# A change to a kernel

A Trainium2 kernel in raw Bass. Each change is traced through the code before it is run; then its result is given, and at the end why.

## The inputs

From the reference program:

~~~python
kernel_name = 'mk_gnn_resnorm_d4_gnn_r32_f0b73e'
~~~

The reference program's inputs, by name, type and shape:

~~~text
x: float32 [3125, 128]
src: int32 [100000]
dst: int32 [100000]
edge_attr_32: float32 [100000, 32]
edge_type_9: int32 [100000]
edge_weight: float32 [100000]
L0_gnn_W1: float32 [128, 128]
L0_gnn_b1: float32 [128]
L0_gnn_W2: float32 [128, 128]
L0_gnn_b2: float32 [128]
L1_gnn_Wq: float32 [128, 128]
L1_gnn_bq: float32 [128]
L1_gnn_Wk: float32 [128, 128]
L1_gnn_bk: float32 [128]
L1_gnn_Wv: float32 [128, 128]
L1_gnn_bv: float32 [128]
L1_gnn_We: float32 [32, 128]
L1_gnn_Wskip: float32 [128, 128]
L1_gnn_bskip: float32 [128]
L1_gnn_W1: float32 [128, 128]
L1_gnn_b1: float32 [128]
L1_gnn_W2: float32 [128, 128]
L1_gnn_b2: float32 [128]
L3_gnn_weights: float32 [3, 18, 128, 128]
L3_gnn_biases: float32 [3, 18, 128]
~~~

## The kernel

This version passes the check below. Parts that the changes do not touch are left out, as marked.

~~~python
from contextlib import ExitStack
import numpy as np
import concourse.bass as bass
from concourse import mybir
ALU = mybir.AluOpType
ACT = mybir.ActivationFunctionType
F32 = mybir.dt.float32
I32 = mybir.dt.int32
U16 = mybir.dt.uint16
BF16 = mybir.dt.bfloat16
AX = mybir.AxisListType
P = 128
D = 128
N = 3125
E = 100000
BLOCKS = -(-N // P)
ROWS = BLOCKS * P
TILES = -(-E // P)
EDGES = TILES * P
PAD_NODE = ROWS - 1
CHUNK = 5
CHUNKS = BLOCKS // CHUNK
CW = CHUNK * D
PAIRS = TILES + BLOCKS - 1
GROUP = 8
ROUNDS = -(-PAIRS // (2 * GROUP))
PAIRS_PAD = ROUNDS * 2 * GROUP
PAIR_BLOCKS = -(-PAIRS_PAD // P)
PAIR_COLS = PAIR_BLOCKS * P
HEADS = 4
HEAD = D // HEADS
EDGE_DIM = 32
# ... lines 33 to 38 stand in the diff
CHUNK_W = 4
REGIONS = 4
SPLITS = -(-WINDOWS // CHUNK_W)
REGION = CHUNK_W * 2 * P
KEYS = NODES * BLOCKS
W_WAYS = 4
W_GROUPS = -(-(TILES + WINDOWS - 1) // GROUP)
# ... lines 46 to 54 left out
BANK = 512
assert PAIRS_PAD % 24 == 0 and PAIRS_PAD + 2 * GROUP <= PAIR_COLS and BLOCKS % CHUNK == 0 and TILES % (2 * SCAT) == 0
assert ROWS % NODES == 0 and KEYS <= P and SPLITS % REGIONS == 0 and REGIONS * REGION <= 8 * BANK and CHUNK_W * (REGIONS - 1) >= GROUP
class Memory:
    spent = []
    def __init__(self, nc, stack):
        self.nc, self.stack = nc, stack
    @classmethod
    def clear(cls, nc):
        nc.clear_and_free_semaphores(cls.spent)
        nc.all_engine_barrier()
        cls.spent = []
    def sb(self, name, shape, dt=F32):
        return self.stack.enter_context(self.nc.sbuf_tensor(name, shape, dt))
    def sem(self, name):
        s = self.nc.alloc_semaphore(name)
        Memory.spent.append(s)
        return s
class Chain:
    def __init__(self, eng, sem, start=0):
        self.eng, self.sem, self.start, self.n = eng, sem, start, 0
    def __call__(self, ins):
        self.n += 1
        ins.then_inc(self.sem, 1)
        self.eng.wait_ge(self.sem, self.start + self.n)
def pairs_of(ps, half, width):
    return [ps[:, (half * GROUP // 2 + j // 2) * BANK + (j % 2) * (BANK // 2):][:, 0:width] for j in range(GROUP)]
def load_and_record(nc, S, dram, w):
    with ExitStack() as stack:
# ... lines 84 to 90 left out
        filled, loaded, placed = m.sem("filled"), m.sem("loaded"), m.sem("placed")
        consts, packed, counted, summed, flagged = (m.sem(n) for n in (
            "consts", "packed", "counted", "fall_sum", "flagged"))
        order, moved = m.sem("rec_order"), S["attr_moved"]
        blank, raw_in, in_place, turned, kept = m.sem("w_blank"), m.sem("raw_in"), S["w_in_place"], m.sem("w_turned"), m.sem("w_kept")
        listed, located = m.sem("listed"), m.sem("located")
        full = E // TILES
        rest = E - full * TILES
        even = full - full % 16
# ... lines 100 to 184 left out
            link(dve.tensor_tensor(falls[:, :], raw["dst"][:, :], raw["next"][:, :], ALU.is_gt))
            dve.tensor_reduce(nfall[:, :], falls[:, :], AX.X, ALU.add).then_inc(counted, 1)
            dve.wait_ge(summed, 1)
            link(dve.tensor_copy(flag_f[:, :], S["ps"][0:1, 0:1]))
# ... lines 189 to 202 left out
def sort_by_key(nc, S, name, field, keys, shift):
    with ExitStack() as stack:
# ... lines 205 to 208 left out
        ones = m.sb(name + "_one", [P, TILES])
# ... lines 210 to 214 left out
        first = m.sb(name + "_first", [P, 1])
        ranked, prefixed, order, again = (m.sem(name + n) for n in ("_ranked", "_prefixed", "_order", "_again"))
        rv = S["rec"][:, :].rearrange("p (c r) -> p c r", r=REC)
        STEPS = 5
# ... lines 219 to 236 left out
                step(dve.tensor_tensor(first[:, :], S["ps"][:, 0:1], total[:, :], ALU.add))
                step(dve.tensor_tensor(total[:, :], S["ps"][:, 1:2], total[:, :], ALU.add))
# ... lines 239 to 252 left out
def scatter_records(nc, S, name, target, attr_from=None, attr_to=None):
    with ExitStack() as stack:
# ... lines 255 to 260 left out
        fetched = [m.sem(f"{name}_fetched{h}") for h in range(2)]
# ... lines 262 to 265 left out
        def _(pool):
            def one_round(i, again):
                for h in range(2):
# ... lines 269 to 280 left out
                    for j in range(h * SCAT, (h + 1) * SCAT):
# ... lines 282 to 284 left out
                        if attr_from is not None:
                            pool.indirect_dma_start(
                                out=attr_to, out_offset=bass.IndirectOffsetOnAxis(ap=place[:, j:j + 1], axis=0),
                                in_=feats[:, j * EDGE_DIM:(j + 1) * EDGE_DIM], in_offset=None).then_inc(sent[h], 16)
# ... lines 289 to 293 left out
        if attr_from is not None:
# ... lines 295 to 299 left out
            def _(sp):
                sp.wait_ge(aside, 16)
                whole = attr_from.rearrange("(p c) d -> p c d", p=P)
                def one_round(i, again):
                    for h in range(2):
                        if again:
                            sp.wait_ge(sent[h], i * per)
                        sp.dma_start(feats[:, h * SCAT * EDGE_DIM:(h + 1) * SCAT * EDGE_DIM].rearrange("p (c d) -> p c d", d=EDGE_DIM),
                                     whole[:, bass.ds(i * (2 * SCAT) + h * SCAT, SCAT), :]).then_inc(fetched[h], 16)
# ... lines 309 to 311 left out
def store_records(nc, S, dram, name, reload=False):
    with ExitStack() as stack:
        moved = Memory(nc, stack).sem(name + "_moved")
        block = stack.enter_context(nc.Block())
        @block.sync
        def _(sp):
            table = dram["rec_by_dst"].rearrange("(p c) r -> p (c r)", p=P)
            ends = (S["rec"][:, :], table) if reload else (table, S["rec"][:, :])
            sp.dma_start(*ends).then_inc(moved, 16)
            if not reload:
# ... lines 322 to 329 stand in the diff
    return first, first + RECORD_PARTS[stage]
class Stair:
    def __init__(self, m, S, name, per, pair_blocks, outputs, stored=False):
        self.name, self.per, self.blocks, self.outputs, self.stored = name, per, pair_blocks, outputs, stored
        self.windows = per != P
        self.cols = pair_blocks * P
        self.steps_of = 2 * pair_blocks + SPLIT_BLOCKS if self.windows else 3 * pair_blocks
        self.rows = m.sb(name + "_rows", [P, pair_blocks, P * REC])
        self.fields = self.rows[:, :, :].rearrange("p b (e r) -> p b e r", r=REC)
        self.nodes = m.sb(name + "_nodes", [P, self.cols]) if stored else None
        self.high_i = m.sb(name + "_highi", [P, self.cols], I32) if self.windows else None
        self.high = m.sb(name + "_high", [P, self.cols]) if self.windows else None
        self.climb = m.sb(name + "_climb", [P, TILES])
        self.pair = m.sb(name + "_pair", [P, pair_blocks])
        self.limit = m.sb(name + "_limit", [P, pair_blocks])
        self.count = m.sb(name + "_count", [P, pair_blocks + SPLIT_BLOCKS])
        self.tile = m.sb(name + "_tile", [P, pair_blocks])
        self.tile_i = m.sb(name + "_tilei", [P, pair_blocks], I32)
        self.blk = m.sb(name + "_blk", [P, pair_blocks])
        self.base = m.sb(name + "_base", [P, pair_blocks])
        self.held = m.sb(name + "_held", [P, pair_blocks])
        self.held_i = m.sb(name + "_heldi", [P, pair_blocks + SPLIT_BLOCKS], I32)
        self.part_i = m.sb(name + "_parti", [P, pair_blocks], I32)
        self.split = m.sb(name + "_split", [P, SPLIT_BLOCKS]) if self.windows else None
        self.columns = m.sb(name + "_columns", [P, self.steps_of])
        self.turned_columns = m.sb(name + "_rowsteps", [self.steps_of, P], I32)
def index_stage(nc, S, dram, tag, node_field, records, specs, send=None):
    with ExitStack() as stack:
# ... lines 358 to 360 left out
        wide = m.sb(tag + "_wide", [P, 2, widest])
        firsts = m.sb(tag + "_firsts", [1, TILES])
        below = m.sb(tag + "_below", [P, TILES])
        ready, fetched, spread, tiled, stepped, flipped, listed = (m.sem(tag + n) for n in (
            "_iota", "_fetched", "_spread", "_tiled", "_stepped", "_flipped", "_listed"))
        got = [m.sem(f"{tag}_got{k}") for k in range(len(stairs))]
        order, built, turned, kept, filed, saved = (m.sem(tag + n) for n in (
            "_order", "_built", "_turned", "_kept", "_filed", "_saved"))
        outputs = [(s, array, what) for s in stairs for array, what in s.outputs]
# ... lines 370 to 374 left out
        def _(pool):
            for s in stairs:
                pool.iota(s.climb[:, :], pattern=[[s.per, TILES]], base=0, channel_multiplier=0,
                          allow_small_or_imprecise_dtypes=True).then_inc(ready, 1)
                pool.iota(s.limit[:, :], pattern=[[s.per * P, s.blocks]], base=s.per, channel_multiplier=s.per,
                          allow_small_or_imprecise_dtypes=True).then_inc(ready, 1)
                pool.iota(s.pair[:, :], pattern=[[P, s.blocks]], base=0, channel_multiplier=1,
                          allow_small_or_imprecise_dtypes=True).then_inc(ready, 1)
# ... lines 383 to 418 left out
        def _(dve):
            link = Chain(dve, order)
            def climb_of(s, k):
                blocks = s.blocks
                if s.windows:
                    link(dve.tensor_scalar_mul(s.held[:, 0:SPLIT_BLOCKS], s.split[:, :], float(s.per)))
                    for c in range(SPLIT_BLOCKS):
                        link(dve.tensor_scalar(below[:, :], S["ps"][:, 0:TILES], s.held[:, c:c + 1], 0.0, ALU.is_lt, ALU.add,
                                               accum_out=s.count[:, blocks + c:blocks + c + 1]))
                link(dve.tensor_tensor(s.climb[:, :], s.climb[:, :], S["ps"][:, 0:TILES], ALU.add))
                for c in range(blocks):
                    link(dve.tensor_scalar(below[:, :], s.climb[:, :], s.limit[:, c:c + 1], 0.0, ALU.is_lt, ALU.add,
                                           accum_out=s.count[:, c:c + 1]))
# ... lines 432 to 436 left out
                steps, held_i, count = s.columns, s.held_i, s.count
# ... lines 438 to 454 left out
                dve.engine_nop().then_inc(stepped, 1)
            dve.wait_ge(spread, 1)
            dve.wait_ge(ready, iotas)
            for k, s in enumerate(stairs):
                climb_of(s, k)
            for k, s in enumerate(stairs):
                dve.wait_ge(flipped, k + 1)
                dve.tensor_copy(s.turned_columns[:, :], S["ps"][0:s.steps_of, (3 + 4 * k) * BANK:(3 + 4 * k) * BANK + P]).then_inc(listed, 1)
            n = 0
            for k, s in enumerate(stairs):
                dve.wait_ge(got[k], 16 * s.blocks)
# ... lines 466 to 472 left out
                for array, what in s.outputs:
                    w = wide[:, n % 2, 0:s.cols].rearrange("p (b e) -> p b e", e=P)
                    if n >= 2:
                        dve.wait_ge(turned, n - 1)
                        if s.stored and n - 2 == sum(len(t.outputs) for t in stairs[:k]):
                            dve.wait_ge(saved, 32)
                    if what == "local":
                        link(dve.tensor_tensor(w, f[:, :, :, node_field], spread_base, ALU.subtract))
# ... lines 481 to 490 stand in the diff
                        link(dve.tensor_tensor(w, f[:, :, :, node_field], spread_base, ALU.subtract))
                        link(dve.scalar_tensor_tensor(w, w, float(BLOCKS), hv, ALU.mult, ALU.add))
                    elif what == "weight":
                        link(dve.tensor_copy(w, f[:, :, :, 3]))
                    if what == "local" and s.stored:
                        link(dve.tensor_copy(s.nodes[:, :].rearrange("p (b e) -> p b e", e=P), f[:, :, :, node_field]))
                    dve.engine_nop().then_inc(built, 1)
                    n += 1
            dve.wait_ge(listed, len(stairs))
        @block.tensor
        def _(pe):
            pe.wait_ge(fetched, 32)
# ... lines 503 to 505 left out
            last.then_inc(spread, 1)
            for k, s in enumerate(stairs):
                pe.wait_ge(stepped, k + 1)
                pe.transpose(S["ps"][0:s.steps_of, (3 + 4 * k) * BANK:(3 + 4 * k) * BANK + P], s.columns[:, :], S["ident"][:, :]).then_inc(flipped, 1)
            pe.wait_ge(listed, len(stairs))
            for n, (s, array, what) in enumerate(outputs):
                pe.wait_ge(built, n + 1)
                if n >= 2:
                    pe.wait_ge(kept, n - 1)
                for c in range(s.blocks):
                    last = pe.transpose(turn_of(n, s.cols)[:, c * P:(c + 1) * P], wide[:, n % 2, c * P:(c + 1) * P], S["ident"][:, :])
                last.then_inc(turned, 1)
        @block.scalar
        def _(act):
            for n, (s, array, what) in enumerate(outputs):
                act.wait_ge(turned, n + 1)
                act.activation(array[:, :], turn_of(n, s.cols), ACT.Copy).then_inc(kept, 1)
            act.wait_ge(kept, len(outputs))
def sort_by_block(nc, S):
    DIGITS = ((0, 12, 4096.0), (32, 6, 64.0), (64, 0, 1.0))
    ROWS3 = 96
    PIECES = [(lo, min(lo + BANK, TILES)) for lo in range(0, TILES, BANK)]
    with ExitStack() as stack:
# ... lines 529 to 536 left out
        ones = m.sb("sb_ones", [ROWS3, TILES])
        column = m.sb("sb_column", [ROWS3, TILES])
        through = m.sb("sb_through", [ROWS3, TILES])
        first = m.sb("sb_first", [ROWS3, 1])
        before = m.sb("sb_before", [ROWS3, 1])
# ... lines 542 to 544 left out
        order, ready, marked, added, asked, told, split, spread, ranked, chose = (m.sem("sb_" + n) for n in (
            "order", "ready", "marked", "added", "asked", "told", "split", "spread", "ranked", "chose"))
        rv = S["rec"][:, :].rearrange("p (c r) -> p c r", r=REC)
        ps = S["ps"]
# ... lines 549 to 566 left out
                dve.tensor_scalar_mul(digit_of[lo:lo + 32, :], S["ident"][lo:lo + 32, lo:lo + BLOCKS], value).then_inc(ready, 1)
# ... lines 568 to 617 left out
def send_records(pool, S, dram, stage):
    first, last = part_of(stage)
    for c in range(first, last):
        pool.indirect_dma_start(out=dram["rec_by_src"], out_offset=bass.IndirectOffsetOnAxis(ap=S["pos"][:, c:c + 1], axis=0),
                                in_=S["rec"][:, c * REC:(c + 1) * REC], in_offset=None).then_inc(S["sent"], 16)
    if last == TILES:
        pool.wait_ge(S["sent"], 16 * TILES)
def link_nodes(nc, S, dram):
    WHOLE, REST = divmod(W_GROUPS, W_WAYS)
    MAIN = KEYS // 16 * 16
    with ExitStack() as stack:
# ... lines 629 to 634 left out
        heated = [m.sem(f"ln_heated{q}") for q in range(W_WAYS)]
        evicted, saved = ([m.sem(f"ln_{n}{r}") for r in range(REGIONS)] for n in ("evicted", "saved"))
        ps, steps = S["ps"], S["win_steps"]
# ... lines 638 to 661 left out
        def _(pe):
            pe.wait_ge(blank, 2)
            pe.sem_inc(paired, W_WAYS)
            def group(i, q):
# ... lines 666 to 670 left out
                pe.wait_ge(heated[q], i * 2 + 2)
# ... lines 672 to 682 left out
        def _(act):
            act.wait_ge(blank, 2)
            act.sem_inc(cleared, REGIONS)
            for r in range(REGIONS):
                act.sem_inc(saved[r], 64)
            with act.Fori(0, SPLITS // REGIONS) as i:
                for r in range(REGIONS):
# ... lines 690 to 692 left out
                    act.wait_ge(saved[r], (i + 1) * 64)
                    act.nop(nofuse=True)
                    act.activation(out[0:KEYS, r, :], ps[0:KEYS, r * REGION:(r + 1) * REGION], ACT.Copy).then_inc(evicted[r], 1)
                    act.wait_ge(evicted[r], i + 1)
                    act.activation(ps[0:KEYS, r * REGION:(r + 1) * REGION], zero[0:KEYS, :], ACT.Copy).then_inc(cleared, 1)
        @block.sync
        def _(sp):
            with sp.Fori(0, SPLITS // REGIONS) as i:
                for r in range(REGIONS):
                    sp.wait_ge(evicted[r], i + 1)
                    for lo, hi in ((0, MAIN), (MAIN, KEYS)):
                        for k in range(2):
                            sp.dma_start(dram["linked"][k, bass.ds(i * (REGIONS * CHUNK_W) + r * CHUNK_W, CHUNK_W), lo:hi, :].rearrange("w k s -> k w s"),
# ... lines 706 to 712 stand in the diff
        links = m.sb(tag + "_links", [P, WAYS, ROWS])
        landed = [m.sem(f"{tag}_landed{q}") for q in range(WAYS)]
        degree = m.sb(tag + "_degree", [P, ROWS]) if which == 0 else None
        cleared, summed, copied, counted = (m.sem(f"{tag}_{n}") for n in ("cleared", "summed", "copied", "counted"))
        ps, half = S["ps"], ROWS // 2
        table = dram["linked"][which].rearrange("w (n h) s -> (w n) (h s)", n=NODES)
        block = stack.enter_context(nc.Block())
        def fetch(eng, lo, hi):
            for b in range(BLOCKS):
                if b >= WAYS:
                    eng.wait_ge(summed, b - WAYS + 1)
                    if which == 0:
                        eng.wait_ge(counted, b - WAYS + 1)
                eng.dma_start(links[:, b % WAYS, lo:hi], table[b * P:(b + 1) * P, lo:hi]).then_inc(landed[b % WAYS], 16)
# ... lines 727 to 732 stand in the diff
        @block.tensor
        def _(pe):
            pe.wait_ge(cleared, 1)
            for b in range(BLOCKS):
                pe.wait_ge(landed[b % WAYS], 32 * (b // WAYS + 1))
                for k in range(BLOCKS):
# ... lines 739 to 741 left out
                last.then_inc(summed, 1)
            if which == 0:
# ... lines 744 to 747 left out
                last.then_inc(summed, 1)
            pe.wait_ge(summed, BLOCKS + (which == 0))
        @block.vector
        def _(dve):
            dve.memset(ps[:, :], 0.0).then_inc(cleared, 1)
            if which == 0:
# ... lines 754 to 760 left out
                dve.wait_ge(summed, BLOCKS + 1)
# ... lines 762 to 765 left out
        def _(pool):
            send_records(pool, S, dram, tag)
def load_columns(nc, S, eng, name, table, start):
    base = table * PAIR_COLS
    limits = [(BLOCKS - 1) * AW, (BLOCKS - 1) * D, (TILES - 1) * P]
    _, values = nc.values_load_multi_w_load_instructions(
# ... lines 772 to 778 stand in the diff
    GROUPS = -(-FIRST // GROUP)
    WHOLE, REST = divmod(GROUPS, WAYS)
    with ExitStack() as stack:
        m = Memory(nc, stack)
        got = m.sb(tag + "_got", [P, WAYS, GROUP, D])
        hot = m.sb(tag + "_hot", [P, WAYS, GROUP, P])
        rows = m.sb(tag + "_rows", [P, SINGLE, GROUP, D])
        landed, summed, heated = ([m.sem(f"{tag}_{n}{q}") for q in range(WAYS)] for n in (
            "landed", "summed", "hot"))
        fetched = [m.sem(f"{tag}_fetched{h}") for h in range(SINGLE)]
# ... lines 789 to 803 stand in the diff
                    for j in range(GROUP):
# ... lines 805 to 811 stand in the diff
        @block.gpsimd
        def _(pool):
            for n in range(GROUPS):
                i, q = divmod(n, WAYS)
                if i:
                    pool.wait_ge(summed[q], i + 1)
                    pool.nop(nofuse=True)
                for j in range(size(n)):
                    c = n * GROUP + j
                    pool.indirect_dma_start(out=got[:, q, j, :], out_offset=None, in_=table,
                                            in_offset=bass.IndirectOffsetOnAxis(ap=index[:, c:c + 1], axis=0)).then_inc(landed[q], 16)
        @block.vector
        def _(dve):
            if fresh:
                dve.memset(ps[:, 0:BLOCKS * D], 0.0).then_inc(cleared, 1)
            dve.tensor_copy(iota[:, :], S["col"][:, :]).then_inc(numbered, 1)
            dve.wait_ge(numbered, 1)
# ... lines 829 to 835 stand in the diff
            for q in range(REST):
                dve.wait_ge(summed[q], WHOLE + 1)
                compare(q, start_of(WHOLE, q))
            for h in range(SINGLE):
                q = REST + h
                dve.wait_ge(summed[q], WHOLE + 1)
                compare(q, FIRST + h * GROUP)
        @block.tensor
        def _(pe):
            for q in range(WAYS):
                pe.sem_inc(summed[q], 1)
            if fresh:
                pe.wait_ge(cleared, 1)
            def add(q, columns, source, pairs=GROUP):
                for j in range(pairs):
                    last = pe.matmul(ps[:, bass.ds(columns[j], width)], hot[:, q, j, :], source[:, j, 0:width],
                                     start=False, stop=True, skip_group_check=True)
                last.then_inc(summed[q], 1)
            def landed_group(i, q, pairs=GROUP):
                columns = load_columns(nc, S, mybir.EngineType.PE, name, 1, start_of(i, q))
# ... lines 856 to 862 stand in the diff
                landed_group(WHOLE, q, size(WHOLE * WAYS + q))
            for h in range(SINGLE):
                q = REST + h
                columns = load_columns(nc, S, mybir.EngineType.PE, name, 1, FIRST + h * GROUP)
                pe.wait_ge(heated[q], WHOLE + 1)
                pe.wait_ge(fetched[h], 16 * P * GROUP)
                add(q, columns, rows[:, h])
            for q in range(REST + SINGLE):
                pe.wait_ge(summed[q], WHOLE + 2)
def layer_norm(dve, link, S, rooted, root_of, t, out_of):
    for b in range(CHUNK):
        last = dve.bn_stats(S["stats"][:, b, :], t[:, b * D:(b + 1) * D])
    link(last)
    dve.nop(nofuse=True)
    for b in range(CHUNK):
        last = dve.bn_aggr(S["moments"][:, b, :], S["stats"][:, b, :])
# ... lines 879 to 883 left out
        last = dve.tensor_scalar(out_of(b), t[:, b * D:(b + 1) * D], S["moments"][:, b, 0:1],
                                 S["rstd"][:, b:b + 1], ALU.subtract, ALU.mult)
    return last
def chunk_of(tensor, i, width=D):
    return tensor[:, bass.ds(i * (CHUNK * width), CHUNK * width)]
def mlp_layer(nc, S, dram, tag, first):
    with ExitStack() as stack:
# ... lines 891 to 901 left out
        averaged, turned, kept, hidden, active, product, biased, gelued, rooted, order, normed = (
            m.sem(f"{tag}_{n}") for n in ("averaged", "turned", "kept", "hidden", "active", "product", "biased",
                                          "gelued", "rooted", "order", "normed"))
        ps, half = S["ps"], CW // 2
# ... lines 906 to 950 left out
            def turn(c):
                if first:
                    pe.wait_ge(averaged, c + 1)
                for b in range(CHUNK):
                    last = pe.transpose(ps[:, b * D:(b + 1) * D], mixed(c)[:, b * D:(b + 1) * D], S["ident"][:, :])
                last.then_inc(turned, 1)
# ... lines 957 to 991 left out
        xs, x_t = m.sb("qkv_xs", [P, CW]), m.sb("qkv_xT", [P, CW])
        kv = m.sb("qkv_kv", [P, CHUNK, 2 * D])
        staged, turned, kept, product, split, saved = (m.sem("qkv_" + n) for n in (
            "staged", "turned", "kept", "product", "split", "saved"))
        ps = S["ps"]
# ... lines 997 to 1039 left out
def scores(nc, S, dram):
    STEP = P // EDGE_DIM
    WAYS = 4
    STEPS = -(-PAIRS // STEP)
    WHOLE, TAIL = divmod(STEPS, WAYS)
# ... lines 1045 to 1053 left out
        landed, featured, placed, turned, kept, heated, product, added, multiplied, scored, saved = (
            [m.sem(f"sc_{n}{h}") for h in range(WAYS)] for n in ("landed", "featured", "placed", "turned",
            "kept", "heated", "product", "added", "multiplied", "scored", "saved"))
        cleared = m.sem("sc_cleared")
        ps = S["ps"]
# ... lines 1059 to 1067 left out
        def turn(q):
            return ps[:, (4 + q % 2) * BANK:(4 + q % 2) * BANK + P]
# ... lines 1070 to 1183 left out
def softmax_maxima(nc, S, dram):
    L = PAIRS_PAD
    HR = HEADS * PAIR_BLOCKS
    with ExitStack() as stack:
        m = Memory(nc, stack)
        turn = m.sb("mx_turn", [P, HR, P])
# ... lines 1190 to 1196 left out
        both = m.sb("mx_both", [P, L])
# ... lines 1198 to 1204 left out
        turned, kept, stored, loaded, order, asked, told, ready, exped, shared, done = (m.sem("mx_" + n) for n in (
            "turned", "kept", "stored", "loaded", "order", "asked", "told", "ready", "exped", "shared", "done"))
        fronted = m.sem("mx_fronted")
        ps = S["ps"]
# ... lines 1209 to 1335 left out
def weigh_values(nc, S, dram):
    WAYS = 6
    GROUPS = -(-PAIRS // GROUP)
    WHOLE, REST = divmod(GROUPS, WAYS)
# ... lines 1340 to 1343 left out
        landed, summed, heated, weighed = ([m.sem(f"wv_{n}{q}") for q in range(WAYS)] for n in ("landed", "summed", "hot", "weighed"))
        cleared, numbered, added = (m.sem("wv_" + n) for n in ("cleared", "numbered", "added"))
        ps = S["ps"]
        iota = ps[:, 7 * BANK:7 * BANK + P]
        block = stack.enter_context(nc.Block())
        def start_of(i, q):
            return i * (WAYS * GROUP) + q * GROUP
# ... lines 1351 to 1409 left out
def residual_norm(nc, S, dram, tag, light, out=None):
    with ExitStack() as stack:
# ... lines 1412 to 1416 left out
        varied, rooted, order, normed, saved = (m.sem(f"{tag}_{n}") for n in ("varied", "rooted", "order", "normed", "saved"))
        block = stack.enter_context(nc.Block())
        @block.vector
        def _(dve):
# ... lines 1421 to 1438 left out
            for b in range(BLOCKS):
                dve.tensor_scalar(x[:, b, :], tv[:, b, :], moments[:, b, 0:1], rstd[:, b:b + 1],
                                  ALU.subtract, ALU.mult).then_inc(normed, 1)
# ... lines 1442 to 1446 left out
        if out is not None:
            @block.sync
            def _(sp):
                whole, cut = (BLOCKS - 1) * P, BLOCKS // 2
                for lo, hi in ((0, cut), (cut, BLOCKS - 1)):
                    sp.wait_ge(normed, hi)
                    sp.dma_start(out[lo * P:hi * P, :].rearrange("(b p) d -> p b d", p=P),
                                 S["x"][:, lo * D:hi * D].rearrange("p (b d) -> p b d", d=D)).then_inc(saved, 16)
# ... lines 1455 to 1531 stand in the diff
    dram = {
        "rec_by_dst": scratch("rec_by_dst", [EDGES, REC]), "rec_by_src": scratch("rec_by_src", [EDGES, REC]),
        "attr": scratch("attr", [EDGES, EDGE_DIM]), "attr_given": scratch("attr_given", [EDGES, EDGE_DIM]),
# ... lines 1535 to 1541 stand in the diff
        m = Memory(nc, stack)
        S = {
            "ident": m.sb("ident", [P, P]), "strict": m.sb("strict", [P, P]), "ones": m.sb("ones", [P, P]),
            "col": m.sb("col", [P, P]), "part": m.sb("part", [P, 1]), "flag": m.sb("flag_i", [1, 1], I32),
            "x": m.sb("x_rows", [P, BLOCKS * D]), "sums": m.sb("sums", [P, BLOCKS * AW]),
            "src_loc": m.sb("src_loc", [P, PAIR_COLS]), "s_msg": m.sb("s_msg", [P, PAIR_COLS], I32),
            "dst_loc": m.sb("dst_loc", [P, PAIR_COLS]), "d_src": m.sb("d_src", [P, PAIR_COLS], I32),
            "d_msg": m.sb("d_msg", [P, PAIR_COLS], I32),
            "src_steps": m.sb("src_steps", [1, 3 * PAIR_COLS], I32), "dst_steps": m.sb("dst_steps", [1, 3 * PAIR_COLS], I32),
# ... lines 1551 to 1554 left out
            "ps": stack.enter_context(nc.psum_tensor("ps", [P, 8 * BANK], F32)),
# ... lines 1556 to 1582 left out
        with ExitStack() as layer:
            a = Memory(nc, layer)
            S["skip"] = a.sb("skip", [P, BLOCKS * D])
            S["alpha"] = a.sb("alpha_cols", [P, HEADS, PAIR_COLS])
            with ExitStack() as early:
                S["q"] = Memory(nc, early).sb("q", [P, BLOCKS * D])
                project(nc, S, dram)
                scores(nc, S, dram)
            softmax_maxima(nc, S, dram)
# ... lines 1592 to 1605 stand in the diff
        "L1_gnn_bskip", "L1_gnn_W1", "L1_gnn_b1", "L1_gnn_W2", "L1_gnn_b2", "L3_gnn_weights", "L3_gnn_biases"]
def kernel(**inputs):
    import numpy as _np
    import concourse.bacc as _bacc
    from concourse import mybir as _mybir
    from concourse.bass_utils import run_bass_kernel_spmd as _run
    nc = _bacc.Bacc("TRN2", target_bir_lowering=False, num_devices=1)
# ... lines 1613 to 1621 left out
~~~

## The check

Each version is built for the chip and then run in the instruction-level simulator with its race detector on. The run must end, and the outputs must be finite and agree with the reference within bounds. A version can fail by a data race, a semaphore race, a deadlock, NaN or inf, wrong values, a read of memory that it has not written, or a refusal by the build. The simulator fills memory that was never written with NaN and refuses most reads of bytes that still belong to an earlier tile.

## Change 1, to the kernel above

~~~diff
--- before.py
+++ after.py
@@ -33,6 +33,9 @@
 AW = D + HEADS
 RELATIONS = 9
 RW = 2 * RELATIONS * D
+HW = RELATIONS * D
+PIECE = 3 * D
+PIECES = HW // PIECE
 REC = 4
 NODES = 5
 WINDOWS = ROWS // NODES
@@ -322,8 +325,8 @@
                 sp.wait_ge(S["attr_moved"], 32)
                 sp.wait_ge(S["w_in_place"], 16 * S["w_parts"])
             sp.wait_ge(moved, 16)
-RECORD_PARTS = {"index": 10, "link": 300, "l0": 70, "m0": 34, "project": 44, "maxima": 90, "weigh": 110, "m1": 40, "l2": 60, "messages": 0}
-RECORD_PARTS["messages"] = TILES - sum(RECORD_PARTS.values())
+RECORD_PARTS = {"index": 10, "link": 300, "l0": 74, "m0": 36, "project": 46, "maxima": 100, "weigh": 110, "m1": 40, "l2": 0}
+RECORD_PARTS["l2"] = TILES - sum(RECORD_PARTS.values())
 def part_of(stage):
     names = list(RECORD_PARTS)
     first = sum(RECORD_PARTS[n] for n in names[:names.index(stage)])
@@ -481,10 +484,7 @@
                     elif what == "source":
                         link(dve.tensor_copy(w, f[:, :, :, 0]))
                     elif what == "message":
-                        link(dve.scalar_tensor_tensor(w, f[:, :, :, 0], float(2 * RELATIONS), f[:, :, :, 2], ALU.mult, ALU.add))
-                    elif what == "back":
-                        link(dve.scalar_tensor_tensor(w, f[:, :, :, 1], float(2 * RELATIONS), f[:, :, :, 2], ALU.mult, ALU.add))
-                        link(dve.tensor_scalar_add(w, w, float(RELATIONS)))
+                        link(dve.scalar_tensor_tensor(w, f[:, :, :, 0], float(RELATIONS), f[:, :, :, 2], ALU.mult, ALU.add))
                     elif what == "low":
                         link(dve.scalar_tensor_tensor(w, hv, -float(P), f[:, :, :, 0], ALU.mult, ALU.add))
                     elif what == "key":
@@ -706,7 +706,7 @@
                                          out[lo:hi, r, :].rearrange("k (w a s) -> k w a s", a=2, s=P)[:, :, k, :]).then_inc(saved[r], 16)
             for r in range(REGIONS):
                 sp.wait_ge(saved[r], 64 * (SPLITS // REGIONS + 1))
-def linked_sum(nc, S, dram, tag, which):
+def linked_sum(nc, S, dram, tag, which, weights=None, biases=None):
     WAYS = 4
     with ExitStack() as stack:
         m = Memory(nc, stack)
@@ -727,6 +727,10 @@
         @block.sync
         def _(sp):
             fetch(sp, 0, half)
+            if weights is not None:
+                last = weights.shape[0] - 1
+                sp.dma_start(S["ms_w"][:, :].rearrange("p (r h) -> p r h", h=D), weights[last].rearrange("r e h -> e r h")).then_inc(S["ms_loaded"], 16)
+                sp.dma_start(S["ms_b"][:, :], biases[last].rearrange("(a r) h -> a (r h)", a=1).to_broadcast([P, RW])).then_inc(S["ms_loaded"], 16)
         @block.scalar
         def _(act):
             fetch(act, half, ROWS)
@@ -772,7 +776,7 @@
         S[name + "_steps"][0:1, bass.ds(start + base, GROUP)], engines=[eng], min_val=0, max_val=limits[table],
         skip_runtime_bounds_check_because="counts of blocks and tiles, capped when they were made")
     return values
-def gather_sum(nc, S, tag, name, table, index, fresh=True):
+def gather_sum(nc, S, dram, tag, name, table, index, fresh=True, back=False):
     width, WAYS = D, 6
     SINGLE = 4
     FIRST = PAIRS - SINGLE * GROUP
@@ -789,15 +793,25 @@
         cleared, numbered = m.sem(tag + "_cleared"), m.sem(tag + "_numbered")
         loc, ps = S[name + "_loc"], S["ps"]
         iota = ps[:, 7 * BANK:7 * BANK + P]
+        if back:
+            y = m.sb(tag + "_y", [P, 2, HW])
+            product, biased = m.sem(tag + "_product"), m.sem(tag + "_biased")
+            saved = [m.sem(f"{tag}_saved{k}") for k in range(2)]
+        areas = (ps[:, BLOCKS * D:BLOCKS * D + PIECE], ps[:, 7 * BANK + P:7 * BANK + P + PIECE])
         block = stack.enter_context(nc.Block())
         def start_of(i, q):
             return i * (WAYS * GROUP) + q * GROUP
         def size(n):
             return min(GROUP, FIRST - n * GROUP)
-        def one_by_one(eng, kind, first):
+        def store(sp, b):
+            sp.wait_ge(biased, 2 + (b + 1) * PIECES)
+            sp.dma_start(dram["y_back"][b * P:(b + 1) * P, :], y[:, b % CHUNK % 2, :]).then_inc(saved[b % CHUNK % 2], 16)
+        def one_by_one(eng, kind, first, stores=()):
             for h in range(first, SINGLE, 2):
                 c = FIRST + h * GROUP
                 for p in range(P):
+                    if h == first and p in stores:
+                        store(eng, stores.index(p))
                     _, wanted = nc.values_load_multi_w_load_instructions(
                         index[p:p + 1, c:c + GROUP], engines=[kind], min_val=0, max_val=table.shape[0] - 1,
                         skip_runtime_bounds_check_because="rows of the table, as the gathers take them")
@@ -805,7 +819,13 @@
                         eng.dma_start(rows[p:p + 1, h, j, :], table[bass.ds(wanted[j], 1), :]).then_inc(fetched[h], 16)
         @block.sync
         def _(sp):
-            one_by_one(sp, mybir.EngineType.SP, 0)
+            if back:
+                for k in range(2):
+                    sp.sem_inc(saved[k], 16)
+            one_by_one(sp, mybir.EngineType.SP, 0, [16 * (b // CHUNK) + 3 * (b % CHUNK) + 6 for b in range(BLOCKS)] if back else ())
+            if back:
+                for k in range(2):
+                    sp.wait_ge(saved[k], 16 * (1 + CHUNKS * ((CHUNK + 1 - k) // 2)))
         @block.scalar
         def _(act):
             one_by_one(act, mybir.EngineType.Activation, 1)
@@ -829,7 +849,23 @@
             def compare(q, start):
                 dve.tensor_tensor(hot[:, q], iota[:, :].unsqueeze(1).to_broadcast([P, GROUP, P]),
                                   loc[:, bass.ds(start, GROUP)].unsqueeze(2).to_broadcast([P, GROUP, P]), ALU.is_equal).then_inc(heated[q], 1)
-            with dve.Fori(0, WHOLE) as i:
+            def bias(i, q):
+                before = i * 3 + q // 2 if q % 2 == 0 else i * 2 + q // 2
+                dve.wait_ge(saved[q % 2], (before + 1) * 16)
+                for k in range(PIECES):
+                    n = q * PIECES + k
+                    dve.wait_ge(product, i * (CHUNK * PIECES) + n + 1)
+                    dve.tensor_tensor(y[:, q % 2, k * PIECE:(k + 1) * PIECE], areas[1] if (q + k) % 2 else areas[0],
+                                      S["ms_b"][:, HW + k * PIECE:HW + (k + 1) * PIECE], ALU.add).then_inc(biased, 1)
+            if back:
+                dve.sem_inc(biased, 2)
+                with dve.Fori(0, CHUNKS) as i:
+                    for q in range(WAYS):
+                        dve.wait_ge(summed[q], i + 1)
+                        compare(q, start_of(i, q))
+                        if q:
+                            bias(i, q - 1)
+            with dve.Fori(CHUNKS if back else 0, WHOLE) as i:
                 for q in range(WAYS):
                     dve.wait_ge(summed[q], i + 1)
                     compare(q, start_of(i, q))
@@ -856,7 +892,18 @@
                 pe.wait_ge(heated[q], i + 1)
                 pe.wait_ge(landed[q], i * (16 * GROUP) + 16 * pairs)
                 add(q, columns, got[:, q], pairs)
-            with pe.Fori(0, WHOLE) as i:
+            def rows_of(i, q):
+                for k in range(PIECES):
+                    n = q * PIECES + k
+                    pe.wait_ge(biased, i * (CHUNK * PIECES) + n + 1)
+                    pe.matmul(areas[1] if (q + k) % 2 else areas[0], S["x_t"][:, i * CW + q * D:i * CW + (q + 1) * D],
+                              S["ms_w"][:, HW + k * PIECE:HW + (k + 1) * PIECE], start=True, stop=True).then_inc(product, 1)
+            for i in range(CHUNKS if back else 0):
+                for q in range(WAYS):
+                    landed_group(i, q)
+                    if q < CHUNK:
+                        rows_of(i, q)
+            with pe.Fori(CHUNKS if back else 0, WHOLE) as i:
                 for q in range(WAYS):
                     landed_group(i, q)
             for q in range(REST):
@@ -1455,77 +1502,149 @@
                 sp.wait_ge(normed, BLOCKS)
                 sp.dma_start(out[whole:N, :], S["x"][0:N - whole, (BLOCKS - 1) * D:]).then_inc(saved, 16)
                 sp.wait_ge(saved, 48)
-def messages(nc, S, dram, weights, biases):
-    PIECES = -(-RW // BANK)
-    BUFS = PIECES
+def messages(nc, S, dram, records):
+    AREAS = 4
+    CLIMB_AT, STEPS_AT, OUTPUTS_AT = 3, 10, 16
     with ExitStack() as stack:
         m = Memory(nc, stack)
-        w = m.sb("ms_w", [P, RW])
-        bias = m.sb("ms_b", [P, RW])
-        xs, x_t = m.sb("ms_xs", [P, CW]), m.sb("ms_xT", [P, CW])
-        y = m.sb("ms_y", [P, 2, RW])
-        loaded, staged, turned, kept, product, biased = (m.sem("ms_" + n) for n in (
-            "loaded", "staged", "turned", "kept", "product", "biased"))
+        y = m.sb("ms_y", [P, 2, HW])
+        s = Stair(m, S, "src", P, PAIR_BLOCKS, None)
+        wide = m.sb("ms_wide", [P, 2, s.cols])
+        firsts = m.sb("ms_firsts", [1, TILES])
+        below = m.sb("ms_below", [P, TILES])
+        turned, kept, product, biased = (m.sem("ms_" + n) for n in ("turned", "kept", "product", "biased"))
         saved = [m.sem(f"ms_saved{k}") for k in range(2)]
+        ready, fetched, spread, tiled, got, stepped, flipped, listed, order, built, flat, placed, filed = (m.sem("ms_" + n) for n in (
+            "ready", "fetched", "spread", "tiled", "got", "stepped", "flipped", "listed", "order", "built", "flat", "placed", "filed"))
         ps = S["ps"]
-        last_layer = weights.shape[0] - 1
+        climbing = ps[:, 6 * BANK:6 * BANK + TILES]
+        flipping = ps[0:s.steps_of, 6 * BANK:6 * BANK + P]
+        flattening = ps[:, 6 * BANK:6 * BANK + s.cols]
+        outputs = (S["src_loc"], S["s_msg"])
+        whole = records.rearrange("(t e) r -> t (e r)", e=P)
         block = stack.enter_context(nc.Block())
+        def area(n):
+            return ps[:, (2 + n % AREAS) * BANK:(2 + n % AREAS) * BANK + PIECE]
         @block.sync
         def _(sp):
-            sp.dma_start(w[:, :].rearrange("p (r h) -> p r h", h=D), weights[last_layer].rearrange("r e h -> e r h")).then_inc(loaded, 16)
-            sp.dma_start(bias[:, :], biases[last_layer].rearrange("(a r) h -> a (r h)", a=1).to_broadcast([P, RW])).then_inc(loaded, 16)
+            even = TILES // 16 * 16
+            starts = whole[:, 0:1]
+            sp.dma_start(firsts[0:1, 0:even].rearrange("o (a b) -> o a b", a=16),
+                         starts[0:even, :].rearrange("(a b) o -> o a b", a=16), allow_slow_non_contiguous=True).then_inc(fetched, 16)
+            sp.dma_start(firsts[0:1, even:TILES], starts[even:TILES, :].rearrange("a o -> o a"),
+                         allow_slow_non_contiguous=True).then_inc(fetched, 16)
+            for b in range(BLOCKS):
+                sp.wait_ge(biased, (b + 1) * PIECES)
+                sp.dma_start(dram["y_forward"][b * P:(b + 1) * P, :], y[:, b % 2, :]).then_inc(saved[b % 2], 16)
+            sp.wait_ge(listed, 1)
+            sp.dma_start(S["src_steps"][0:1, :].rearrange("o (c p) -> o c p", p=P), s.turned_columns[:, :]).then_inc(filed, 16)
+            sp.wait_ge(filed, 16)
             for k in range(2):
-                sp.sem_inc(saved[k], 16)
-            with sp.Fori(0, BLOCKS // CHUNK) as i:
-                for b in range(CHUNK):
-                    sp.wait_ge(biased, i * (CHUNK * PIECES) + (b + 1) * PIECES + BUFS)
-                    sp.dma_start(dram["y"][bass.ds(i * (CHUNK * P) + b * P, P), :], y[:, 0, :] if b % 2 == 0 else y[:, 1, :]).then_inc(saved[b % 2], 16)
-            sp.wait_ge(saved[0], 16 * (1 + 3 * CHUNKS))
-            sp.wait_ge(saved[1], 16 * (1 + 2 * CHUNKS))
+                sp.wait_ge(saved[k], 16 * ((BLOCKS + 1 - k) // 2))
         @block.gpsimd
         def _(pool):
-            send_records(pool, S, dram, "messages")
+            pool.iota(s.climb[:, :], pattern=[[P, TILES]], base=0, channel_multiplier=0,
+                      allow_small_or_imprecise_dtypes=True).then_inc(ready, 1)
+            pool.iota(s.limit[:, :], pattern=[[P * P, s.blocks]], base=P, channel_multiplier=P,
+                      allow_small_or_imprecise_dtypes=True).then_inc(ready, 1)
+            pool.iota(s.pair[:, :], pattern=[[P, s.blocks]], base=0, channel_multiplier=1,
+                      allow_small_or_imprecise_dtypes=True).then_inc(ready, 1)
+            pool.wait_ge(tiled, 1)
+            pool.nop(nofuse=True)
+            for c in range(s.blocks):
+                pool.indirect_dma_start(out=s.rows[:, c, :], out_offset=None, in_=whole,
+                                        in_offset=bass.IndirectOffsetOnAxis(ap=s.tile_i[:, c:c + 1], axis=0)).then_inc(got, 16)
         @block.scalar
         def _(act):
-            with act.Fori(0, CHUNKS) as i:
-                act.wait_ge(product, i * (CHUNK * PIECES) + 1)
-                act.nop(nofuse=True)
-                act.activation(xs[:, :], chunk_of(S["x"], i), ACT.Copy).then_inc(staged, 1)
-                act.wait_ge(turned, i + 1)
-                act.activation(x_t[:, :], ps[:, 0:CW], ACT.Copy).then_inc(kept, 1)
+            for c in range(CHUNKS):
+                act.wait_ge(turned, c + 1)
+                act.activation(S["x_t"][:, c * CW:(c + 1) * CW], ps[:, 0:CW], ACT.Copy).then_inc(kept, 1)
+            for n in range(2):
+                act.wait_ge(flat, n + 1)
+                act.activation(outputs[n][:, :], flattening, ACT.Copy).then_inc(placed, 1)
+            act.wait_ge(placed, 2)
         @block.tensor
         def _(pe):
-            pe.wait_ge(loaded, 32)
-            pe.sem_inc(product, 1)
-            with pe.Fori(0, CHUNKS) as i:
-                pe.wait_ge(staged, i + 1)
+            def turn(c):
+                if c:
+                    pe.wait_ge(kept, c)
                 for b in range(CHUNK):
-                    last = pe.transpose(ps[:, b * D:(b + 1) * D], xs[:, b * D:(b + 1) * D], S["ident"][:, :])
+                    last = pe.transpose(ps[:, b * D:(b + 1) * D], S["x"][:, c * CW + b * D:c * CW + (b + 1) * D], S["ident"][:, :])
                 last.then_inc(turned, 1)
-                pe.wait_ge(kept, i + 1)
-                for b in range(CHUNK):
-                    for k in range(PIECES):
-                        n = b * PIECES + k
-                        cols = min(BANK, RW - k * BANK)
-                        bank = 2 + n % BUFS
-                        pe.wait_ge(biased, i * (CHUNK * PIECES) + n + 1)
-                        pe.matmul(ps[:, bank * BANK:bank * BANK + cols], x_t[:, b * D:(b + 1) * D],
-                                  w[:, k * BANK:k * BANK + cols], start=True, stop=True).then_inc(product, 1)
+            def flatten(n):
+                pe.wait_ge(built, n + 1)
+                if n:
+                    pe.wait_ge(placed, n)
+                for c in range(s.blocks):
+                    last = pe.transpose(flattening[:, c * P:(c + 1) * P], wide[:, n, c * P:(c + 1) * P], S["ident"][:, :])
+                last.then_inc(flat, 1)
+            turn(0)
+            pe.wait_ge(S["ms_loaded"], 32)
+            for b in range(BLOCKS):
+                if b == CLIMB_AT:
+                    pe.wait_ge(fetched, 32)
+                    for lo in range(0, TILES, BANK):
+                        last = pe.matmul(climbing[:, lo:min(lo + BANK, TILES)], S["ones"][0:1, :], firsts[0:1, lo:min(lo + BANK, TILES)],
+                                         start=True, stop=True)
+                    last.then_inc(spread, 1)
+                if b == STEPS_AT:
+                    pe.wait_ge(stepped, 1)
+                    pe.transpose(flipping, s.columns[:, :], S["ident"][:, :]).then_inc(flipped, 1)
+                if b % CHUNK == 0:
+                    pe.wait_ge(kept, b // CHUNK + 1)
+                for k in range(PIECES):
+                    n = b * PIECES + k
+                    if n >= AREAS:
+                        pe.wait_ge(biased, n - AREAS + 1)
+                    pe.matmul(area(n), S["x_t"][:, b * D:(b + 1) * D], S["ms_w"][:, k * PIECE:(k + 1) * PIECE],
+                              start=True, stop=True).then_inc(product, 1)
+                if b % CHUNK == 1 and b + CHUNK < BLOCKS:
+                    turn(b // CHUNK + 1)
+            pe.wait_ge(listed, 1)
+            flatten(0)
+            flatten(1)
         @block.vector
         def _(dve):
-            dve.sem_inc(biased, BUFS)
-            dve.wait_ge(loaded, 32)
-            with dve.Fori(0, CHUNKS) as i:
-                for b in range(CHUNK):
-                    before = i * 3 + b // 2 if b % 2 == 0 else i * 2 + b // 2
-                    dve.wait_ge(saved[b % 2], (before + 1) * 16)
-                    for k in range(PIECES):
-                        n = b * PIECES + k
-                        cols = min(BANK, RW - k * BANK)
-                        bank = 2 + n % BUFS
-                        dve.wait_ge(product, i * (CHUNK * PIECES) + n + 2)
-                        dve.tensor_tensor(y[:, b % 2, k * BANK:k * BANK + cols], ps[:, bank * BANK:bank * BANK + cols],
-                                          bias[:, k * BANK:k * BANK + cols], ALU.add).then_inc(biased, 1)
+            link = Chain(dve, order)
+            def climb():
+                dve.wait_ge(spread, 1)
+                dve.wait_ge(ready, 3)
+                link(dve.tensor_tensor(s.climb[:, :], s.climb[:, :], climbing, ALU.add))
+                for c in range(s.blocks):
+                    link(dve.tensor_scalar(below[:, :], s.climb[:, :], s.limit[:, c:c + 1], 0.0, ALU.is_lt, ALU.add,
+                                           accum_out=s.count[:, c:c + 1]))
+                link(dve.tensor_scalar(s.tile[:, :], s.count[:, 0:s.blocks], 1.0, 1.0, ALU.max, ALU.subtract))
+                dve.tensor_copy(s.tile_i[:, :], s.tile[:, :]).then_inc(tiled, 1)
+                link(dve.tensor_tensor(s.blk[:, :], s.pair[:, :], s.tile[:, :], ALU.subtract))
+                link(dve.tensor_scalar_mul(s.base[:, :], s.blk[:, :], float(P)))
+                link(dve.tensor_scalar_min(s.held[:, :], s.blk[:, :], float(BLOCKS - 1)))
+                for n, (source, factor) in enumerate(((s.held, AW), (s.held, D), (s.tile, P))):
+                    link(dve.tensor_scalar_mul(s.columns[:, n * s.blocks:(n + 1) * s.blocks], source[:, :], float(factor)))
+                dve.engine_nop().then_inc(stepped, 1)
+            def outputs_of():
+                dve.wait_ge(got, 16 * s.blocks)
+                f = s.fields
+                w = [wide[:, n, :].rearrange("p (b e) -> p b e", e=P) for n in range(2)]
+                dve.tensor_tensor(w[0], f[:, :, :, 0], s.base[:, :].unsqueeze(2).to_broadcast([P, s.blocks, P]), ALU.subtract).then_inc(built, 1)
+                dve.scalar_tensor_tensor(w[1], f[:, :, :, 1], float(RELATIONS), f[:, :, :, 2], ALU.mult, ALU.add).then_inc(built, 1)
+            dve.wait_ge(S["ms_loaded"], 32)
+            for b in range(BLOCKS):
+                if b >= 2:
+                    dve.wait_ge(saved[b % 2], 16 * (b // 2))
+                for k in range(PIECES):
+                    n = b * PIECES + k
+                    dve.wait_ge(product, n + 1)
+                    dve.tensor_tensor(y[:, b % 2, k * PIECE:(k + 1) * PIECE], area(n),
+                                      S["ms_b"][:, k * PIECE:(k + 1) * PIECE], ALU.add).then_inc(biased, 1)
+                if b == CLIMB_AT:
+                    climb()
+                if b == STEPS_AT:
+                    dve.wait_ge(flipped, 1)
+                    dve.tensor_copy(s.turned_columns[:, :], flipping).then_inc(listed, 1)
+                if b == OUTPUTS_AT:
+                    outputs_of()
+            dve.wait_ge(biased, BLOCKS * PIECES)
+            dve.wait_ge(built, 2)
 def gnn_kernel(nc, ins, out):
     def scratch(name, shape, dt=F32):
         return nc.dram_tensor(name, shape, dt, kind="Internal").ap()
@@ -1535,7 +1654,7 @@
         "linked": scratch("linked", [2, WINDOWS, KEYS, P]), "loc": scratch("loc", [PAIR_COLS, P]),
         "node": scratch("node", [PAIR_COLS * P + P]), "kv": scratch("kv", [ROWS, 2 * D]),
         "ve": scratch("ve", [PAIRS_PAD, P, D]), "alpha": scratch("alpha", [HEADS, PAIR_COLS, P]),
-        "y": scratch("y", [ROWS, RW]),
+        "y_forward": scratch("y_forward", [ROWS, HW]), "y_back": scratch("y_back", [ROWS, HW]),
     }
     Memory.spent = []
     with ExitStack() as stack:
@@ -1592,14 +1711,16 @@
             weigh_values(nc, S, dram)
             mlp_layer(nc, S, dram, "m1", False)
         Memory.clear(nc)
-        linked_sum(nc, S, dram, "l2", 1)
-        residual_norm(nc, S, dram, "n2", True)
-        messages(nc, S, dram, ins["L3_gnn_weights"], ins["L3_gnn_biases"])
-        index_stage(nc, S, dram, "ixs", 0, dram["rec_by_src"],
-                    [("src", P, PAIR_BLOCKS, [(S["src_loc"], "local"), (S["s_msg"], "back")])])
-        table = dram["y"].rearrange("n (r d) -> (n r) d", d=D)
-        gather_sum(nc, S, "g3", "dst", table, S["d_msg"])
-        gather_sum(nc, S, "g4", "src", table, S["s_msg"], fresh=False)
+        tables = [dram[k].rearrange("n (r d) -> (n r) d", d=D) for k in ("y_forward", "y_back")]
+        with ExitStack() as third:
+            t = Memory(nc, third)
+            S["ms_w"], S["ms_b"], S["x_t"] = (t.sb("ms_" + n, [P, width]) for n, width in (("w", RW), ("b", RW), ("xT", ROWS)))
+            S["ms_loaded"] = t.sem("ms_loaded")
+            linked_sum(nc, S, dram, "l2", 1, ins["L3_gnn_weights"], ins["L3_gnn_biases"])
+            residual_norm(nc, S, dram, "n2", True)
+            messages(nc, S, dram, dram["rec_by_src"])
+            gather_sum(nc, S, dram, "g3", "dst", tables[0], S["d_msg"], back=True)
+        gather_sum(nc, S, dram, "g4", "src", tables[1], S["s_msg"], fresh=False)
         residual_norm(nc, S, dram, "n3", False, out=out)
 _INS = ["x", "src", "dst", "edge_attr_32", "edge_type_9", "edge_weight", "L0_gnn_W1", "L0_gnn_b1", "L0_gnn_W2", "L0_gnn_b2",
         "L1_gnn_Wq", "L1_gnn_bq", "L1_gnn_Wk", "L1_gnn_bk", "L1_gnn_Wv", "L1_gnn_bv", "L1_gnn_We", "L1_gnn_Wskip",
~~~

### Trace

1. Hunks in order.
 - Constants: HW=1152, PIECE=384, PIECES=3.
 - `RECORD_PARTS` is redistributed and the rest goes to "l2".
 - The index branches use factor RELATIONS=9, and "back" goes.
 - `linked_sum` issues two DMAs into `ms_w` and `ms_b`, counted on `ms_loaded`.
 - `gather_sum` gains `back`: `y`, `product`, `biased`, `saved`, two PSUM areas, stores in the SP loop, a bias loop on DVE, and unrolled PE groups with `rows_of`.
 - `messages` is rewritten: forward half plus the src stair, in banks 0-7.
 - Scratch `y` is split in two, and the main sequence is reordered under `third`.

2. Constants. N=3125 gives BLOCKS=25, ROWS=3200, TILES=782, PAIRS=806, PAIR_BLOCKS=7, PAIR_COLS=896, CHUNKS=5. The record parts are 10+300+74+36+46+100+110+40+0=716, so "l2" gets 66. `part_of("l2")` ends at 782. Pool in `linked_sum` calls `send_records(pool, S, dram, tag)` with tag "l2" and waits for 16*782, so `rec_by_src` is complete before `messages` reads it.

3. Index values. `d_msg` is src*9+type, at most 3199*9+8=28799. `tables[0]` has 3200*9=28800 rows. `s_msg` is f[1]*9+f[2] into `y_back`, whose columns come from `ms_w[:, HW+...]`, relations 9 to 17. The old form added RELATIONS in an 18-wide table, so the meaning is the same.

4. Who fills `ms_w`, `ms_b`, `x_t`? SP in `linked_sum` adds 16 twice to `ms_loaded`. PE and DVE in `messages` both wait for 32 before use. `x_t` is filled by ACT under `kept`, and PE waits `kept >= b//5+1` at b=0,5,10,15,20. By g3 all 25 blocks are there, and `third` closes only after g3.

5. `messages`, PSUM. Turns use columns 0:640 (banks 0-1), and areas use banks 2-5. Matmul n waits `biased >= n-3`, so piece n-4 in the same bank is read: n=4 waits 1, n=74 waits 71. `turn(1)` at b=1 waits `kept >= 1`, after ACT's read. `climbing` is columns 3072:3854, cut at 512, in banks 6-7. `flipping` follows `stepped`, behind the last linked read. `flatten(0)` follows `listed`; `flatten(1)` follows `placed >= 1`. Each transpose is 128 wide from a multiple of 128, so none crosses a bank.

6. `messages`, progress. PE at b=3 waits `fetched` 32, issued first on SP. DVE finishes b=3 and climbs with `spread`. PE at b=10 waits `stepped`, which DVE gives right after b=3. DVE at b=10 waits `flipped`, which PE issues before the matmuls of b=10. Pool waits `tiled`; DVE at b=16 waits `got` 112 from seven gathers. None of these waits forms a cycle. DVE reusing `y` at b=2 waits 16, at b=24 waits `saved[0] >= 192`, the twelve earlier stores; SP ends on 208 and 192.

7. Stair arithmetic. `count` is at most 782, so `tile` is 0..781. Padding pairs have base >= 25*128=3200, above every node, so their local number is negative and never matches. Column tables are held*132, held*128, tile*128, matching `limits`. Whether the three-dimensional view of `src_steps` against two-dimensional `turned_columns` equals the old code is in left-out lines.

8. g3 counters. `biased` starts at 2 and matmul n (global) waits n+1, so pieces up to n-2 are read. Areas follow (q+k)%2: pieces 0..14 give 0,1,0,...,0. Piece 15 (i=1,q=0,k=0) is area 0 again. Its wait is 16, met after fourteen pieces, so could it overwrite piece 14 unread? PE first runs `landed_group(1, 0)`, which waits `heated[0] >= 2`. DVE gives that with compare(0) of trip 1, issued after bias(0,4) on a strict FIFO engine. That wait covers piece 14, and the same holds at every later turn of i.

9. `y` slots in g3. Slots go 0,1,0,1,0 and then 0. bias(1,0) has before=3 and waits 64 = 16 initial + three stores. bias(4,4) has before=14, waits 240. The end waits are 16*(1+15)=256 and 16*(1+10)=176. Only one store per slot is in flight, so no partial count can satisfy a wait. Stores sit at p=6,9,...,82, all below 128, and `fetched` is awaited by PE only at the end.

10. g3 progress. bias(i,q-1) stands after compare(q). PE's third piece in `rows_of(i,0)` needs the first bias, which, besides its `saved[0]` and `product` waits, needs `summed[1] >= i+1`, an earlier trip. Group 5 is compared before bias(i,4). The chain advances. WHOLE=16, REST=1: the remaining loops run i=5..15 with correct absolute counts.

11. Written bits. areas[0] is columns 3200:3584 of bank 6, which also holds block 24 (3072:3200). `start=True` clears the whole bank's bits. Would that lose a block 24 sum? The interleaved part covers pairs 0..239 of 806 sorted ones, blocks up to about 8 of 25. Block 24 comes near the end, after the last `rows_of`. Its first add overwrites the memset zero and later ones accumulate. g4 issues no start=True matmul. Data of the iota in bank 7 is untouched, since only bits are cleared.

12. Bank sharing. areas[1] is 3712:4096, bank 7, beside `iota` 3584:3712. DVE's `compare(q+1)` reads bank 7 while PE may run `rows_of(i,q)`: its first two pieces wait only on bias(i,q-1), issued before that compare. No semaphore orders them, and the Trainium skill calls simultaneous access to one bank and quadrant a collision. The bytes are disjoint. In time, the compare of 1024 elements takes about 1.2 us after the last bias; PE must first load columns, wait eight gathers from the serial Pool queue and run eight fp32 matmuls. Overlap is therefore unlikely in a timed run, though it is open structurally.

13. Space. g3 adds got 24576, hot 24576, rows 16384, y 9216, plus 31232 for `third`: 105984 bytes. Printed persistent tensors are roughly 67 KB. The usable limit is about 212992, but lines 1551 to 1554 are left out, so the total cannot be formed.

14. Weighing. Counts, values and lifetimes close. The riskiest new access is the PE write to areas[1] beside the DVE read of `iota`; disjoint columns and the intervening `landed_group` waits keep it apart in practice, not by a semaphore. The forecast is a pass, with a bank conflict as the main alternative.

Verdict before the run: it passes the check (chance of passing: 64 in 100).

### Result

The version failed with a data race.

~~~text
PsumBankConflict: PSUM bank conflict (core 0): PE WRITE(ps) and the earlier DVE READ(ps) both use PSUM bank 7, partitions 0-31, and nothing orders them: the earlier instruction is DVE instruction #2257 and engine PE is only synchronized with DVE instructions through #2256.
Prior Instruction I-44577 : DVE TensorTensor out=[dt.float32@g3_hot_set+1024:[[6144, 128], [1, 1024]]] in=[dt.float32@ps_set+3584:[[4096, 128], [0, 8], [1, 128]], dt.float32@dst_loc_set:R[DVE_tmp_44582][[896, 128], [1, 8], [0, 128]]] op=AluOpType.is_equal  update:S[g3_hot1]++1
Current Instruction I-44847 :  PE Matmult wait:S[g3_biased]>=2 out=[dt.float32@ps_set+3712:[[4096, 128], [1, 384]]] in=[dt.float32@ms_w_set+1536:[[2304, 128], [1, 384]], dt.float32@ms_xT_set:[[3200, 128], [1, 128]]] start_tensor_calc=True stop_tensor_calc=True tile_size=(128, 128) tile_position=(0, 0)  update:S[g3_product]++1
~~~

## Trying a fix

Step 12 found this fault: DVE #2257 is `compare(1)` reading `iota` at column 3584, and the PE write at 3712 with `biased>=2` is the second piece of `rows_of(0, 0)`. DVE must read the numbers outside bank 7 during g3; `S["col"]` already holds them.

~~~diff
--- before.py
+++ after.py
@@ -793,5 +793,5 @@
         cleared, numbered = m.sem(tag + "_cleared"), m.sem(tag + "_numbered")
         loc, ps = S[name + "_loc"], S["ps"]
-        iota = ps[:, 7 * BANK:7 * BANK + P]
+        iota = S["col"][:, :] if back else ps[:, 7 * BANK:7 * BANK + P]
         if back:
             y = m.sb(tag + "_y", [P, 2, HW])
@@ -845,6 +845,7 @@
             if fresh:
                 dve.memset(ps[:, 0:BLOCKS * D], 0.0).then_inc(cleared, 1)
-            dve.tensor_copy(iota[:, :], S["col"][:, :]).then_inc(numbered, 1)
-            dve.wait_ge(numbered, 1)
+            if not back:
+                dve.tensor_copy(iota[:, :], S["col"][:, :]).then_inc(numbered, 1)
+                dve.wait_ge(numbered, 1)
             def compare(q, start):
                 dve.tensor_tensor(hot[:, q], iota[:, :].unsqueeze(1).to_broadcast([P, GROUP, P]),
~~~

In g3 the only DVE reads of bank 7 left are the bias reads, which `product` and `biased` order against PE. Area 0 shares bank 6 only with block 24, whose sums come after the interleaved trips. No space is added, and g4 keeps its PSUM copy. The compare now has two SBUF inputs, both from partition 0. A second fault hidden later in g3 or g4 is the remaining risk; a pass is likely. Chance of passing: 84 in 100.

The patched version passed the check.

The pass shows that the check found no further fault on these inputs; the patched version was not run on a chip. Moving the read is one cure, not the only one: waits that order each compare against the row matmuls into bank 7 would also do. That block 24's sums come after the interleaved trips rests on how the destinations of the drawn inputs are spread, not on a wait. The patch cures the fault: with `back`, `compare` takes its numbers from `S["col"]` and no longer touches bank 7. No wait is added, so compares and row matmuls may still overlap, and no part of the change is lost. In g3 `numbered` is now allocated without use. Both hunks were tested together.

## Why change 1 failed

The rule that decides comes from the Trainium skill's PSUM page: two engines must be kept apart by bank and quadrant, and disjoint columns do not help. Before the change, `gather_sum` had no TensorE write into the bank of `iota`: its sums end at column 3200, so the compares had that bank to themselves.

On a chip an actual overlap raises `PSUM_COLLISION` and can corrupt the read. Whether these two would overlap in time is not run; gather latency may often keep them apart, but no wait guarantees it.

The trace in hindsight. Step 12 reached the fault, wrote "No semaphore orders them", and then discounted it with "Overlap is therefore unlikely in a timed run". The stated check includes a race detector, so a time estimate could not settle it.

The step also spoke of a compare running "after the last bias". In trip 0 no bias precedes `compare(1)`, and the first two pieces are covered by the initial 2 alone. Putting n=1 into `i * (CHUNK * PIECES) + n + 1` gives 2 and shows this directly.

Step 14 says that the `landed_group` waits keep the pair apart "in practice, not by a semaphore". As an order, they cover `compare(q)`, not `compare(q+1)`. Its "disjoint columns" contradicts the collision rule cited in step 12.

Step 8's recount holds, and the patched version still rests on it: piece 15 waits for 16, and `heated[0]` >= 2 covers piece 14. Step 13's sum of 105984 bytes also recounts correctly.

To carry over. When matmul outputs are placed in a PSUM bank and quadrant that another engine also accesses, find for each such pair of accesses the wait or draining barrier that orders one after the other, counting any initial semaphore credit; where there is none, add one or move one of the two accesses to another bank or quadrant. Neither disjoint columns nor an estimate of timing replaces that.
